# A change to a kernel

A Trainium2 kernel in Tile. Each change is traced through the code before it is run; then its result is given, and at the end why.

## The inputs

The reference program's inputs, by name, type and shape:

~~~text
x: float32 [4, 256, 256]
ctx_1024: float32 [4, 4096, 256]
L0_xattn_Wq1: float32 [256, 512]
L0_xattn_Wk1: float32 [256, 512]
L0_xattn_Wv1: float32 [256, 512]
L0_xattn_Wk2: float32 [256, 512]
L0_xattn_Wv2: float32 [256, 512]
L0_xattn_Wo: float32 [512, 256]
L0_xattn_bo: float32 [256]
L0_attn_ln_w: float32 [256]
L0_attn_ln_b: float32 [256]
L0_attn_r_w1: float32 [256, 128]
L0_attn_r_b1: float32 [128]
L0_attn_r_w2: float32 [128, 1]
L0_attn_r_b2: float32 [1]
L0_attn_Wq: float32 [256, 256]
L0_attn_bq: float32 [256]
L0_attn_Wk: float32 [256, 256]
L0_attn_bk: float32 [256]
L0_attn_Wv: float32 [256, 256]
L0_attn_bv: float32 [256]
L0_attn_Wo: float32 [256, 256]
L0_attn_bo: float32 [256]
L0_attn_in_w: float32 [256, 1024]
L0_attn_conv_w: float32 [512, 4]
L0_attn_conv_b: float32 [512]
L0_attn_xproj_w: float32 [512, 48]
L0_attn_dt_w: float32 [16, 512]
L0_attn_dt_b: float32 [512]
L0_attn_A_log: float32 [512, 16]
L0_attn_Dp: float32 [512]
L0_attn_out_w: float32 [512, 256]
L0_ffn_router_w: float32 [8, 256]
L0_ffn_w_gate: float32 [8, 512, 256]
L0_ffn_w_up: float32 [8, 512, 256]
L0_ffn_w_down: float32 [8, 256, 512]
~~~

## The kernel

This version passes the check below. Parts that the changes do not touch are left out, as marked.

~~~python
from contextlib import ExitStack
import concourse.bass as bass
import concourse.tile as tile
from concourse import mybir
from concourse.masks import make_identity
from concourse._compat import with_exitstack
F32 = mybir.dt.float32
AF = mybir.ActivationFunctionType
ALU = mybir.AluOpType
AX = mybir.AxisListType
PSUM = bass.MemoryType.PSUM
P = 128
B, T, D = 4, 256, 256
S = 4096
NT = B * T // P
KD = D // P
H, HD = 8, 64
INNER = H * HD
NKEY = S + T
AH, AHD = 16, 16
KTOP = T // 4
NBOT = T - KTOP
DIN, DS, DC, DTR = 512, 16, 4, 16
NDT = DIN // P
NSS = B * NBOT
E, HID = 8, 512
NHC = HID // P
EPS = 1e-5
def bc(ap, axis, n):
    ap = ap.unsqueeze(axis)
    shape = list(ap.shape)
    shape[axis] = n
    return ap.to_broadcast(shape)
@with_exitstack
def perceiver_layer(ctx: ExitStack, tc: tile.TileContext, a: dict, out: bass.AP):
    nc = tc.nc
    const = ctx.enter_context(tc.tile_pool(name="const", bufs=1))
    resid = ctx.enter_context(tc.tile_pool(name="resid", bufs=1))
    small = ctx.enter_context(tc.tile_pool(name="small", bufs=2))
    x_sb = resid.tile([P, NT, D], F32, name="x_sb")
    nc.sync.dma_start(out=x_sb, in_=a["x"].rearrange("b (h p) d -> p (b h) d", p=P))
    ident = const.tile([P, P], F32, name="ident")
    make_identity(nc, ident)
    ones = const.tile([P, P], F32, name="ones")
    nc.gpsimd.memset(ones, 1.0)
    eps_t = const.tile([P, 1], F32, name="eps_t")
    nc.gpsimd.memset(eps_t, EPS)
    def row_bc(name):
        t = const.tile([P, D], F32, name=f"{name}_bc")
        nc.scalar.dma_start(out=t, in_=a[name].partition_broadcast(P))
        return t
    def col(pool, name, n):
        t = pool.tile([P, n], F32, name=f"{name}_col")
        nc.scalar.dma_start(out=t, in_=a[name].rearrange("(c p) -> p c", p=P))
        return t
    def rows(pool, name, n, m, q=None):
        t = pool.tile([P, n, m], F32, name=f"{name}_sb")
        (q or nc.scalar).dma_start(out=t, in_=a[name].rearrange("(c p) m -> p c m", p=P))
        return t
    ln_w = row_bc("ln_w")
    ln_b = row_bc("ln_b")
    bv_bc = row_bc("bv")
    abo_bc = row_bc("abo")
    r_w1 = rows(const, "r_w1", KD, P)
    r_w2 = rows(const, "r_w2", 1, 1)
    r_b1 = col(const, "r_b1", 1)
    r_b2 = const.tile([P, 1], F32, name="r_b2_bc")
    nc.scalar.dma_start(out=r_b2, in_=a["r_b2"].partition_broadcast(P))
    def layernorm(dst, src):
        mv = small.tile([P, NT, 2], F32, name="mv")
        for t in range(NT):
            st = small.tile([P, 6], F32, name="st")
            nc.vector.bn_stats(out=st, in_=src[:, t, :])
            nc.vector.bn_aggr(out=mv[:, t, :], in_=st)
        rs = small.tile([P, NT], F32, name="rs")
        nc.scalar.activation(rs, mv[:, :, 1], AF.Sqrt, bias=eps_t)
        nc.vector.reciprocal(rs, rs)
        for t in range(NT):
            nc.vector.tensor_scalar(
                out=dst[:, t, :], in0=src[:, t, :], scalar1=mv[:, t, 0:1],
                scalar2=rs[:, t : t + 1], op0=ALU.subtract, op1=ALU.mult,
            )
    def transpose_tokens(psp, tag, dst, src):
        for c in range(KD):
            for t0 in range(0, NT, 4):
                pt = psp.tile([P, 512], F32, tag=tag, name="ptok")
                for j in range(4):
                    nc.tensor.transpose(
                        pt[:, j * P : (j + 1) * P], src[:, t0 + j, c * P : (c + 1) * P], ident
                    )
                nc.scalar.copy(dst[:, c, t0 * P : (t0 + 4) * P], pt)
    QK = NKEY // 4
    SQ = S // 4
    CK = 512
    NCH = S // CK
    OFF = 149
    PIECES = ((0, 363), (363, 875), (875, QK))
    NHP = H // 2
    NG = B * NHP
    NJ = QK // 32
    with ExitStack() as s1:
        xs = s1.enter_context(tc.tile_pool(name="xs", bufs=1))
        ctp = s1.enter_context(tc.tile_pool(name="xctx", bufs=4))
        wk = s1.enter_context(tc.tile_pool(name="xwk", bufs=2))
        ps_s = s1.enter_context(tc.tile_pool(name="ps_s", bufs=1, space=PSUM))
        ps_o = s1.enter_context(tc.tile_pool(name="ps_o", bufs=1, space=PSUM))
        ps_m = s1.enter_context(tc.tile_pool(name="ps_m", bufs=1, space=PSUM))
        def load_weights(G):
            hp = G % NHP
            t = wk.tile([P, 5, KD, P], F32, tag="wh", name="wh")
            for i, name in enumerate(("wq1", "wk2", "wv2", "wk1", "wv1")):
                nc.sync.dma_start(
                    out=t[:, i],
                    in_=a[name].rearrange("(c p) m -> p c m", p=P)[:, :, hp * P : (hp + 1) * P],
                )
            return t
        def load_ctx(b, g):
            t = ctp.tile([P, KD, CK], F32, tag="ctx", name="ctx")
            nc.sync.dma_start(
                out=t,
                in_=a["ctxT"][b].rearrange("(c p) k -> p c k", p=P)[:, :, g * CK : (g + 1) * CK],
            )
            return t
        weights = {0: load_weights(0)}
        wo = xs.tile([P, NHC, D], F32, name="xwo_sb")
        bo_bc = row_bc("xbo")
        x1T = xs.tile([P, KD, NT * P], F32, name="x1T")
        x1 = wk.tile([P, NT, D], F32, tag="pt0", name="x1")
        layernorm(x1, x_sb)
        transpose_tokens(ps_m, "m", x1T, x1)
        nc.gpsimd.tensor_tensor(x_sb, x_sb, bc(bo_bc, 1, NT), ALU.add)
        dm = xs.tile([P, 32], F32, name="dm")
        nc.vector.tensor_reduce(
            out=dm, in_=ident.rearrange("p (c i) -> p i c", c=4), axis=AX.X, op=ALU.add
        )
        kts, qTs, vts, sus, sps, nbs, pts, pos, aos, lss = ({} for _ in range(10))
        m2s, nms = {}, {}
        def keys_out(G, k0, ps):
            n = ps.shape[1] // 4
            nc.scalar.copy(
                kts[G][:, :, k0 : k0 + n].rearrange("p q (k i) -> p q k i", i=32),
                ps.rearrange("p (k q i) -> p q k i", q=4, i=32),
            )
        def k_chunk(G, g):
            b = G // NHP
            if g == 0:
                kts[G] = wk.tile([P, 4, QK], F32, tag="kt", name="kt")
            ct = load_ctx(b, g)
            ps = ps_m.tile([P, 512], F32, tag="m", name="psk")
            for c in range(KD):
                nc.tensor.matmul(
                    ps, weights[G][:, 1, c, :], ct[:, c, :],
                    start=(c == 0), stop=(c == KD - 1),
                )
            keys_out(G, g * (CK // 4), ps)
        def k_self(G):
            tok = slice(G // NHP * T, (G // NHP + 1) * T)
            ps = ps_m.tile([P, 512], F32, tag="m", name="psks")
            for i, w in ((0, 3), (1, 0)):
                for c in range(KD):
                    nc.tensor.matmul(
                        ps[:, i * T : (i + 1) * T], weights[G][:, w, c, :], x1T[:, c, tok],
                        start=(c == 0), stop=(c == KD - 1),
                    )
            keys_out(G, SQ, ps[:, :T])
            qTs[G] = wk.tile([P, T], F32, tag="qT", name="qT")
            nc.scalar.activation(qTs[G], ps[:, T:], AF.Copy, scale=HD ** -0.5)
        def v_chunk(G, g):
            b = G // NHP
            n = 4 if g < NCH else 2
            v = wk.tile([P, 4, P], F32, tag="v", name="v", bufs=NCH + 1)
            ps = ps_m.tile([P, 512], F32, tag="m", name="psv")
            if g < NCH:
                ct = load_ctx(b, g)
            for i in range(n):
                for c in range(KD):
                    if g < NCH:
                        lhsT, w = ct[:, c, i * P : (i + 1) * P], 2
                    else:
                        lhsT, w = x1T[:, c, b * T + i * P : b * T + (i + 1) * P], 4
                    nc.tensor.matmul(
                        ps[:, i * P : (i + 1) * P], lhsT, weights[G][:, w, c, :],
                        start=(c == 0), stop=(c == KD - 1),
                    )
            nc.scalar.copy(
                v[:, :n, :].rearrange("p k d -> p (k d)"), ps[:, : n * P]
            )
            vts[G, g] = v
        def scores(n):
            G, s = divmod(n, 8)
            sus[n] = [
                ps_s.tile([P, 3 * 512], F32, tag=f"s{j}", name=f"su{j}") for j in range(2)
            ]
            for lo, hi in PIECES:
                for q in range(4):
                    for j in range(2):
                        r = slice(j * HD, (j + 1) * HD)
                        nc.tensor.matmul(
                            sus[n][j][q * 32 : (q + 1) * 32, OFF + lo : OFF + hi],
                            qTs[G][r, s * 32 : (s + 1) * 32], kts[G][r, q, lo:hi],
                            start=True, stop=True,
                        )
        def copy_max(n):
            nms[n] = wk.tile([P, 2], F32, tag="nm", name="nm")
            sps[n] = [
                wk.tile([P, QK], F32, tag=f"sp{j}", name=f"sp{j}") for j in range(2)
            ]
            for j in range(2):
                nc.vector.tensor_scalar(
                    out=sps[n][j], in0=sus[n][j][:, OFF : OFF + QK], scalar1=1.0, scalar2=None,
                    op0=ALU.mult, op1=ALU.max, accum_out=nms[n][:, j : j + 1],
                )
        def stat_turn(n):
            st = sus[n][1][:2, OFF + QK : OFF + QK + P]
            nc.tensor.transpose(st, nms[n], ident)
            m2s[n] = wk.tile([2, 32], F32, tag="m2", name="m2")
            nc.vector.tensor_reduce(
                out=m2s[n], in_=st.rearrange("p (q i) -> p i q", q=4), axis=AX.X, op=ALU.max,
                negate=True,
            )
        def stat_back(n):
            st = sus[n][1][:, OFF + QK + P : OFF + QK + P + 2]
            for q in range(4):
                nc.tensor.matmul(
                    st[q * 32 : (q + 1) * 32, :], m2s[n], ident[:2, :2], start=True, stop=True,
                )
            nbs[n] = wk.tile([P, 2], F32, tag="nb", name="nb")
            nc.vector.tensor_copy(nbs[n], st)
        def exps(n):
            G, s = divmod(n, 8)
            b, hp = divmod(G, NHP)
            if n % 32 == 0:
                lss[b] = wk.tile([P, NHP, 8, 2], F32, tag="ls", name="ls")
            for j in range(2):
                nc.scalar.activation(
                    sps[n][j], sps[n][j], AF.Exp, bias=nbs[n][:, j : j + 1],
                    accum_out=lss[b][:, hp, s, j : j + 1],
                )
        def turn(n, j):
            m, i = divmod(n, 4)
            if i == 0:
                pts[m, j] = wk.tile([P, 4, QK], F32, tag=f"pt{j}", name=f"pt{j}")
            nc.vector.transpose(pts[m, j][:, i, :], sps[n][j])
        def values(m, j0, j1):
            if j0 == 0:
                pos[m] = ps_o.tile([P, P], F32, tag="o", name="po")
            for k in range(j0, j1):
                for j in range(2):
                    nc.tensor.matmul(
                        pos[m][j * HD : (j + 1) * HD, :],
                        vts[m // 2, k // 4][:, k % 4, j * HD : (j + 1) * HD],
                        pts[m, j][:, :, k * 32 : (k + 1) * 32],
                        start=(k == 0), stop=(k == NJ - 1),
                    )
            if j1 == NJ:
                G, half = divmod(m, 2)
                b, hp = divmod(G, NHP)
                if m % 8 == 0:
                    aos[b] = wk.tile([P, NHP, T], F32, tag="ao", name="ao", bufs=1)
                nc.vector.tensor_copy(aos[b][:, hp, half * P : (half + 1) * P], pos[m])
                if m % 8 == 7:
                    later.extend(finish_batch(b))
        def finish_batch(b):
            def sums():
                ps = ps_m.tile([P, 512], F32, tag="m", name="psl")
                nc.tensor.matmul(
                    ps[:32, :64], dm, lss[b].rearrange("p h s j -> p (h s j)"),
                    start=True, stop=True,
                )
                rl = wk.tile([32, NHP, 8, 2], F32, tag="rl", name="rl", bufs=1)
                nc.vector.reciprocal(rl.rearrange("p h s j -> p (h s j)"), ps[:32, :64])
                lss[b] = rl
            def scale(hp):
                dg = wk.tile([32, 2, 8, 32], F32, tag="dg", name="dg", bufs=1)
                for j in range(2):
                    nc.gpsimd.tensor_tensor(
                        dg[:, j], bc(lss[b][:, hp, :, j], 2, 32), bc(dm[:32, :], 1, 8), ALU.mult
                    )
                ps = ps_m.tile([P, 512], F32, tag="m", name="psr")
                for j in range(2):
                    nc.tensor.matmul(
                        ps[j * HD : (j + 1) * HD, :T], ones[:32, :HD],
                        dg[:, j].rearrange("p s i -> p (s i)"), start=True, stop=True,
                    )
                nc.vector.tensor_tensor(aos[b][:, hp, :], aos[b][:, hp, :], ps[:, :T], ALU.mult)
            def project(half):
                ps = ps_m.tile([P, 512], F32, tag="m", name="psx")
                for hp in range(NHP):
                    nc.tensor.matmul(
                        ps[:, :D], aos[b][:, hp, half * P : (half + 1) * P], wo[:, hp, :],
                        start=(hp == 0), stop=(hp == NHP - 1),
                    )
                t = 2 * b + half
                nc.vector.tensor_tensor(x_sb[:, t, :], x_sb[:, t, :], ps[:, :D], ALU.add)
            yield sums
            for hp in range(NHP):
                yield lambda hp=hp: scale(hp)
            for half in range(2):
                yield lambda half=half: project(half)
        later = []
        with tc.manual_schedule():
            for g in range(NCH):
                k_chunk(0, g)
            k_self(0)
            nc.sync.dma_start(out=wo, in_=a["xwo"].rearrange("(c p) m -> p c m", p=P))
            N = 8 * NG
            for n in range(N + 5):
                G, s = divmod(n, 8)
                if n < N:
                    scores(n)
                if 1 <= n <= N:
                    exps(n - 1)
                if n < N:
                    copy_max(n)
                chunks = []
                if s == 0 and G + 1 < NG:
                    weights[G + 1] = load_weights(G + 1)
                    chunks = [lambda: k_chunk(G + 1, 0), lambda: k_chunk(G + 1, 1)]
                elif 1 <= s <= 4 and G < NG:
                    chunks = [lambda: v_chunk(G, 2 * s - 2), lambda: v_chunk(G, 2 * s - 1)]
                    if s == 4:
                        chunks.append(lambda: v_chunk(G, NCH))
                elif s >= 5 and G + 1 < NG:
                    chunks = [
                        lambda: k_chunk(G + 1, 2 * s - 8), lambda: k_chunk(G + 1, 2 * s - 7)
                    ]
                    if s == 7:
                        chunks.append(lambda: k_self(G + 1))
                m, p = divmod(n - 5, 4)
                if n >= 5:
                    values(m, 8 * p, 8 * p + 4)
                if chunks:
                    chunks[0]()
                if n >= 5:
                    values(m, 8 * p + 4, 8 * p + 8 if p < 3 else NJ)
                if n < N:
                    stat_turn(n)
                if 1 <= n <= N:
                    turn(n - 1, 0)
                for f in chunks[1:]:
                    f()
                if n < N:
                    stat_back(n)
                if 1 <= n <= N:
                    turn(n - 1, 1)
                for _ in range(min(2, len(later))):
                    later.pop(0)()
            for f in later:
                f()
    w2p = ctx.enter_context(tc.tile_pool(name="w2p", bufs=1))
    awq = rows(w2p, "awq", KD, D)
    awk = rows(w2p, "awk", KD, D)
    awv = rows(w2p, "awv", KD, D)
    awo = rows(w2p, "awo", KD, D)
    bq = col(w2p, "bq", KD)
    bk = col(w2p, "bk", KD)
    in_w = rows(w2p, "in_w", KD, 2 * DIN)
    out_w = rows(w2p, "out_w", NDT, D)
    conv_w = rows(w2p, "conv_w", NDT, DC)
    conv_b = col(w2p, "conv_b", NDT)
    xproj = rows(w2p, "xproj_w", NDT, DTR + 2 * DS)
    dt_w = w2p.tile([DTR, DIN], F32, name="dt_w_sb")
    nc.scalar.dma_start(out=dt_w, in_=a["dt_w"])
    dt_b = col(w2p, "dt_b", NDT)
    amat = rows(w2p, "A_log", NDT, DS)
    dp = col(w2p, "Dp", NDT)
    nc.scalar.activation(amat, amat, AF.Exp)
    nc.vector.tensor_scalar_mul(amat, amat, -1.0)
    with ExitStack() as s2:
        keep = s2.enter_context(tc.tile_pool(name="keep", bufs=1))
        ps_a = s2.enter_context(tc.tile_pool(name="ps_a", bufs=2, space=PSUM))
        ps_b = s2.enter_context(tc.tile_pool(name="ps_b", bufs=2, space=PSUM))
        ps_y = s2.enter_context(tc.tile_pool(name="ps_y", bufs=2, space=PSUM))
        uT = keep.tile([P, KD, NSS], F32, name="uT")
        aT = keep.tile([P, KD, B * KTOP], F32, name="aT")
        permT = keep.tile([P, NT, T], F32, name="permT")
        dsort = keep.tile([P, NT, D], F32, name="dsort")
        with tc.tile_pool(name="gate", bufs=1) as gp:
            xn = gp.tile([P, NT, D], F32, name="xn")
            layernorm(xn, x_sb)
            nc.gpsimd.tensor_tensor(x_sb, x_sb, xn, ALU.add)
            xn2 = gp.tile([P, NT, D], F32, name="xn2")
            layernorm(xn2, xn)
            nc.vector.tensor_tensor(xn2, xn2, bc(ln_w, 1, NT), ALU.mult)
            nc.vector.tensor_tensor(xn2, xn2, bc(ln_b, 1, NT), ALU.add)
            xnT = gp.tile([P, KD, NT * P], F32, name="xnT")
            transpose_tokens(ps_b, "b", xnT, xn2)
            hT = gp.tile([P, NT * P], F32, name="hT")
            ps = ps_a.tile([P, 2, 512], F32, tag="a", name="psh")
            for n in range(2):
                for c in range(KD):
                    nc.tensor.matmul(
                        ps[:, n, :], r_w1[:, c, :], xnT[:, c, n * 512 : (n + 1) * 512],
                        start=(c == 0), stop=(c == KD - 1),
                    )
            nc.scalar.activation(
                hT.rearrange("p (n m) -> p n m", n=2), ps, AF.Gelu_apprx_tanh, bias=r_b1
            )
            w2b = gp.tile([P, P], F32, name="w2b")
            nc.vector.tensor_copy(w2b, r_w2[:, 0, :].to_broadcast([P, P]))
            srow = gp.tile([P, B, T], F32, name="srow")
            ps = ps_a.tile([P, 2, 512], F32, tag="a", name="pssc")
# ... lines 403 to 406 left out
            nc.vector.tensor_scalar_add(
                srow.rearrange("p b t -> p (b t)"), ps.rearrange("p n m -> p (n m)"), r_b2
            )
            diag = gp.tile([P, NT, P], F32, name="diag")
            nc.vector.tensor_tensor(
                diag, srow.rearrange("p b (h j) -> p (b h) j", h=2), bc(ident, 1, NT), ALU.mult
            )
            scol = gp.tile([P, B, 2], F32, name="scol")
            nc.vector.tensor_reduce(
                out=scol.rearrange("p b h -> p (b h)"), in_=diag, axis=AX.X, op=ALU.add
            )
            rank = gp.tile([P, B, 2], F32, name="rank")
            for h in range(2):
                lower = gp.tile([P, T], F32, tag="lower", name="lower", bufs=2)
                nc.gpsimd.memset(lower, 1.0)
                nc.gpsimd.affine_select(
                    out=lower, in_=lower, compare_op=ALU.is_gt, fill=0.0,
                    base=h * P, pattern=[[-1, T]], channel_multiplier=1,
                )
                sc = bc(scol[:, :, h], 2, T)
                gt = gp.tile([P, B, T], F32, tag="gt", name="gt", bufs=2)
                eq = gp.tile([P, B, T], F32, tag="eq", name="eq", bufs=2)
                nc.vector.tensor_tensor(gt, srow, sc, ALU.is_gt)
                nc.vector.tensor_tensor(eq, srow, sc, ALU.is_equal)
                nc.vector.tensor_tensor(eq, eq, bc(lower, 1, B), ALU.mult)
                nc.vector.tensor_tensor(gt, gt, eq, ALU.add)
                nc.vector.tensor_reduce(out=rank[:, :, h], in_=gt, axis=AX.X, op=ALU.add)
            top = gp.tile([P, B, 2], F32, name="top")
            nc.vector.tensor_scalar(
                out=top, in0=rank, scalar1=float(KTOP), scalar2=None, op0=ALU.is_lt
            )
            tri = gp.tile([P, P], F32, name="tri")
            nc.gpsimd.affine_select(
                out=tri, in_=ones, compare_op=ALU.is_gt, fill=0.0, base=0,
                pattern=[[1, P]], channel_multiplier=-1,
            )
            ps = ps_b.tile([P, 512], F32, tag="b", name="psn")
# ... lines 444 to 447 left out
            cnt = gp.tile([P, B, 2], F32, name="cnt")
            nc.vector.tensor_copy(cnt.rearrange("p b h -> p (b h)"), ps[:, 0:NT])
            nc.vector.tensor_tensor(cnt[:, :, 1], cnt[:, :, 1], ps[:, NT : NT + B], ALU.add)
            tokid = gp.tile([P, B, 2], F32, name="tokid")
            nc.gpsimd.iota(
                tokid, pattern=[[0, B], [P, 2]], base=0, channel_multiplier=1,
                allow_small_or_imprecise_dtypes=True,
            )
            low = gp.tile([P, B, 2], F32, name="low")
            nc.vector.tensor_tensor(low, tokid, cnt, ALU.subtract)
            pos = gp.tile([P, B, 2], F32, name="pos")
            nc.vector.tensor_scalar_add(pos, cnt, float(NBOT))
            nc.vector.tensor_tensor(pos, pos, low, ALU.subtract)
            nc.vector.tensor_tensor(pos, pos, top, ALU.mult)
            nc.vector.tensor_tensor(pos, pos, low, ALU.add)
            posid = gp.tile([P, T], F32, name="posid")
            nc.gpsimd.iota(
                posid, pattern=[[1, T]], base=0, channel_multiplier=0,
                allow_small_or_imprecise_dtypes=True,
            )
            perm = gp.tile([P, NT, T], F32, name="perm")
            nc.vector.tensor_tensor(
                perm, bc(posid, 1, NT), bc(pos.rearrange("p b h -> p (b h)"), 2, T), ALU.is_equal
            )
            for b in range(B):
                ps = ps_b.tile([P, 512], F32, tag="b", name="psg")
# ... lines 474 to 481 left out
                nc.vector.tensor_copy(uT[:, :, b * NBOT : (b + 1) * NBOT], v[:, :, :NBOT])
                nc.scalar.copy(aT[:, :, b * KTOP : (b + 1) * KTOP], v[:, :, NBOT:])
                pt = ps_b.tile([P, 512], F32, tag="b", name="pspt")
                for q in range(2):
                    for h in range(2):
                        nc.tensor.transpose(
                            pt[:, q * T + h * P : q * T + (h + 1) * P],
                            perm[:, 2 * b + h, q * P : (q + 1) * P], ident,
                        )
                nc.scalar.copy(
                    permT[:, 2 * b : 2 * b + 2, :].rearrange("p q t -> p (q t)"), pt
                )
        with tc.tile_pool(name="att", bufs=1) as ap_, tc.tile_pool(name="att2", bufs=2) as ap2:
            hm1 = ap_.tile([P, 8], F32, name="hm1")
            hmask = ap_.tile([P, 8], F32, name="hmask")
            nc.gpsimd.affine_select(
                out=hm1, in_=ones[:, :8], compare_op=ALU.is_ge, fill=0.0, base=0,
                pattern=[[-AHD, 8]], channel_multiplier=1,
            )
            nc.gpsimd.affine_select(
                out=hmask, in_=hm1, compare_op=ALU.is_gt, fill=0.0, base=AHD,
                pattern=[[AHD, 8]], channel_multiplier=-1,
            )
            qa = ap_.tile([P, KD, T], F32, name="qa")
            ka = ap_.tile([P, KD, T], F32, name="ka")
            for dst, wt, bias, s in ((qa, awq, bq, AHD ** -0.5), (ka, awk, bk, 1.0)):
                ps = ps_b.tile([P, 512], F32, tag="b", name="psqk")
# ... lines 509 to 514 left out
                for m in range(KD):
                    nc.vector.tensor_scalar(
                        out=dst[:, m, :], in0=ps[:, m * T : (m + 1) * T],
                        scalar1=bias[:, m : m + 1], scalar2=s, op0=ALU.add, op1=ALU.mult,
                    )
            vbd = []
            for b in range(B):
                v = ap_.tile([P, AH // 2, 2, AHD], F32, name=f"vbd{b}")
                nc.gpsimd.memset(v, 0.0)
                ps = ps_b.tile([P, 512], F32, tag="b", name="psva")
                for j in range(2):
                    r = slice(j * KTOP, (j + 1) * KTOP)
                    for c in range(KD):
                        nc.tensor.matmul(
# ... lines 529 to 531 left out
                for j in range(2):
                    r = slice(j * KTOP, (j + 1) * KTOP)
                    nc.vector.tensor_tensor(
                        v[r, :, j, :],
                        ps[r, :D].rearrange("p (a j d) -> p a j d", j=2, d=AHD)[:, :, j, :],
                        bv_bc[r, :].rearrange("p (a j d) -> p a j d", j=2, d=AHD)[:, :, j, :],
                        ALU.add,
                    )
                vbd.append(v)
            for bp in range(B // 2):
                ps = ps_a.tile([P, 2, 512], F32, tag="a", name="psas")
                for j in range(2):
                    b = 2 * bp + j
                    for m in range(KD):
                        kbd = ap2.tile([P, 8, KTOP], F32, tag="kbd", name="kbd")
                        nc.vector.tensor_tensor(
                            kbd, bc(ka[:, m, b * KTOP : (b + 1) * KTOP], 1, 8),
                            bc(hmask, 2, KTOP), ALU.mult,
                        )
                        nc.tensor.matmul(
# ... lines 552 to 556 left out
                mx = ap2.tile([P, AH], F32, name="amx")
                nc.vector.tensor_reduce(out=mx, in_=sv, axis=AX.X, op=ALU.max)
                pa = ap2.tile([P, AH, KTOP], F32, name="pa")
                nc.vector.tensor_tensor(pa, sv, bc(mx, 2, KTOP), ALU.subtract)
                nc.scalar.activation(pa, pa, AF.Exp)
                sm = ap2.tile([P, AH], F32, name="asm")
                nc.vector.tensor_reduce(out=sm, in_=pa, axis=AX.X, op=ALU.add)
                nc.vector.reciprocal(sm, sm)
                pt = ps_a.tile([P, 2, 512], F32, tag="a", name="psat")
                paf = pa.rearrange("p h k -> p (h k)")
                for i in range(AH // 2):
                    nc.tensor.transpose(
                        pt[:, i // 4, (i % 4) * P : (i % 4 + 1) * P],
                        paf[:, i * P : (i + 1) * P], ident,
                    )
                paT = ap2.tile([P, AH // 2, P], F32, name="paT")
# ... lines 573 to 575 left out
                po = ps_b.tile([P, 512], F32, tag="b", name="psao")
# ... lines 577 to 584 left out
                oa = ap2.tile([P, AH, AHD], F32, name="oa")
# ... lines 586 to 589 left out
                pt = ps_b.tile([P, 512], F32, tag="b", name="psoT")
# ... lines 591 to 594 left out
                oaT = ap2.tile([P, KD, P], F32, name="oaT")
                nc.scalar.copy(oaT.rearrange("p c q -> p (c q)"), pt[:, : KD * P])
                for j in range(2):
                    b = 2 * bp + j
                    pd = ps_b.tile([P, 512], F32, tag="b", name="psad")
# ... lines 600 to 608 left out
        with ExitStack() as s3:
            sp = s3.enter_context(tc.tile_pool(name="ssm", bufs=1))
            xc = sp.tile([P, NDT, NSS], F32, name="xc")
            zs = sp.tile([P, NDT, NSS], F32, name="zs")
            delta = sp.tile([P, NDT, NSS], F32, name="delta")
            projT = sp.tile([DTR + 2 * DS, NSS], F32, name="projT")
            sel = sp.tile([DTR + 2 * DS, 2 * DS, P], F32, name="sel")
# ... lines 616 to 620 left out
            HS = NSS // 2
            def halves(t):
                return t.rearrange("p (n m) -> p n m", n=2)
            with tc.tile_pool(name="pre", bufs=2) as pre:
                def in_proj(m):
                    ps = ps_a.tile([P, 2, 512], F32, tag="a", name="psin")
                    for n in range(2):
                        for c in range(KD):
                            nc.tensor.matmul(
                                ps[:, n, :HS], in_w[:, c, m * P : (m + 1) * P],
                                uT[:, c, n * HS : (n + 1) * HS],
                                start=(c == 0), stop=(c == KD - 1),
                            )
                    return ps
                for m in range(NDT):
                    ps = in_proj(m)
                    xi = pre.tile([P, B, DC - 1 + NBOT], F32, name="xi")
# ... lines 638 to 642 left out
                    acc = pre.tile([P, B, NBOT], F32, name="acc")
# ... lines 644 to 658 left out
                ps = ps_a.tile([P, 2, 512], F32, tag="a", name="pspr")
# ... lines 660 to 667 left out
                ev = pre.tile([P, NDT, NSS], F32, name="ev", bufs=1)
                for m in range(NDT):
                    ps = ps_a.tile([P, 2, 512], F32, tag="a", name="psdt")
# ... lines 671 to 685 left out
            bcp = s3.enter_context(tc.tile_pool(name="bcp", bufs=1))
            grp = s3.enter_context(tc.tile_pool(name="grp", bufs=2))
            SG = 4
            for bh in range(2):
                cols = slice(bh * HS, (bh + 1) * HS)
                bcs = []
                for o, name in ((0, "bb"), (DS, "cb")):
                    t = bcp.tile([P, DS, HS], F32, name=name)
                    for s in range(0, DS, 2):
                        ps = ps_a.tile([P, 2, 512], F32, tag="a", name="psbc")
# ... lines 696 to 703 left out
                for m in range(NDT):
                    du = grp.tile([P, HS], F32, name="du")
                    nc.vector.tensor_tensor(du, delta[:, m, cols], xc[:, m, cols], ALU.mult)
                    py = ps_y.tile([P, 512], F32, tag="y", name="py")
                    for s0 in range(0, DS, SG):
                        da = grp.tile([P, SG, HS], F32, name="da")
# ... lines 710 to 717 left out
                        db = grp.tile([P, SG, HS], F32, name="db")
# ... lines 719 to 721 left out
                        hs = grp.tile([P, SG, HS], F32, name="hs")
# ... lines 723 to 734 left out
                    yv = grp.tile([P, HS], F32, name="yv", bufs=1)
# ... lines 736 to 740 left out
                for b in (2 * bh, 2 * bh + 1):
                    for q, n in ((0, P), (1, NBOT - P)):
                        pd = ps_b.tile([P, 512], F32, tag="b", name="pssd")
# ... lines 744 to 750 left out
                    for h in range(2):
                        pd = ps_b.tile([P, 512], F32, tag="b", name="psback")
# ... lines 753 to 760 left out
    with ExitStack() as s4:
        fp = s4.enter_context(tc.tile_pool(name="ffn", bufs=1))
        fw = s4.enter_context(tc.tile_pool(name="ffw", bufs=3))
        fk = s4.enter_context(tc.tile_pool(name="ffk", bufs=3))
        ps_g = s4.enter_context(tc.tile_pool(name="ps_g", bufs=2, space=PSUM))
        ps_u = s4.enter_context(tc.tile_pool(name="ps_u", bufs=2, space=PSUM))
        ps_d = s4.enter_context(tc.tile_pool(name="ps_d", bufs=3, space=PSUM))
        def load_expert(e):
            ts = []
            for name, n, m in (("gateT", KD, HID), ("upT", KD, HID), ("downT", NHC, D)):
                t = fw.tile([P, n, m], F32, tag=name, name=name)
                nc.sync.dma_start(out=t, in_=a[name][e].rearrange("(c p) m -> p c m", p=P))
                ts.append(t)
            return ts
        experts = [load_expert(0)]
        routerT = rows(fp, "routerT", KD, E, nc.sync)
        x4T = fp.tile([P, KD, NT * P], F32, name="x4T")
        x4 = fp.tile([P, NT, D], F32, name="x4")
        layernorm(x4, x_sb)
        transpose_tokens(ps_d, "d", x4T, x4)
        lg = fp.tile([P, NT, E], F32, name="lg")
        ps = ps_d.tile([P, 512], F32, tag="d", name="pslg")
# ... lines 783 to 789 left out
        before = fp.tile([P, E, E], F32, name="before")
# ... lines 791 to 795 left out
        comb = fp.tile([P, NT, E], F32, name="comb")
        rk = fp.tile([P, NT, E], F32, name="rk")
        for t in range(NT):
            gt = fk.tile([P, E, E], F32, name="gt8")
            eq = fk.tile([P, E, E], F32, name="eq8")
# ... lines 801 to 807 left out
        mx = fp.tile([P, NT], F32, name="fmx")
# ... lines 809 to 812 left out
        sm = fp.tile([P, NT], F32, name="fsm")
# ... lines 814 to 817 left out
        for e in range(E):
# ... lines 819 to 821 left out
            hT = fp.tile([P, NHC, NT * P], F32, tag="hT", name="hTe", bufs=2)
            for n in range(2):
                nn = slice(n * 512, (n + 1) * 512)
                for m in range(NHC):
                    pg = ps_g.tile([P, 512], F32, tag="g", name="pg")
                    pu = ps_u.tile([P, 512], F32, tag="u", name="pu")
# ... lines 828 to 833 left out
                    sg = fk.tile([P, 512], F32, name="sg")
                    nc.scalar.activation(sg, pg, AF.Silu)
                    nc.vector.tensor_tensor(hT[:, m, nn], sg, pu, ALU.mult)
            for t in range(NT):
                pd = ps_d.tile([P, 512], F32, tag="d", name="pde")
# ... lines 839 to 847 left out
                if e == E - 1:
                    nc.sync.dma_start(out=outr[:, t, :], in_=x_sb[:, t, :])
def _layout(i):
    x, f = "L0_xattn_", "L0_attn_"
    r = {
# ... lines 853 to 868 left out
def kernel(**inputs):
# ... lines 870 to 874 left out
    for name, v in _layout({k: np.asarray(v) for k, v in inputs.items()}).items():
        v = np.ascontiguousarray(v)
        arrays[f"in_{name}"] = v
        args[name] = nc.dram_tensor(
            f"in_{name}", v.shape, mybir.dt.from_np(v.dtype), kind="ExternalInput"
        ).ap()
    out = nc.dram_tensor("out", (B, T, D), F32, kind="ExternalOutput").ap()
# ... lines 882 to 885 left out
~~~

## The check

Each version is built for the chip and then run in the instruction-level simulator with its race detector on. The run must end, and the outputs must be finite and agree with the reference within bounds. A version can fail by a data race, a semaphore race, a deadlock, NaN or inf, wrong values, a read of memory that it has not written, or a refusal by the build. The simulator fills memory that was never written with NaN and refuses most reads of bytes that still belong to an earlier tile. Tile gives a tile its slot at its first write; tiles of one tag take their slots in the order in which the code first writes them, while other ready work may be reordered; a deadlock over slots is found when the kernel is built.

## Change 1, to the kernel above

~~~diff
--- before.py
+++ after.py
@@ -38,7 +38,6 @@
     resid = ctx.enter_context(tc.tile_pool(name="resid", bufs=1))
     small = ctx.enter_context(tc.tile_pool(name="small", bufs=2))
     x_sb = resid.tile([P, NT, D], F32, name="x_sb")
-    nc.sync.dma_start(out=x_sb, in_=a["x"].rearrange("b (h p) d -> p (b h) d", p=P))
     ident = const.tile([P, P], F32, name="ident")
     make_identity(nc, ident)
     ones = const.tile([P, P], F32, name="ones")
@@ -57,25 +56,26 @@
         t = pool.tile([P, n, m], F32, name=f"{name}_sb")
         (q or nc.scalar).dma_start(out=t, in_=a[name].rearrange("(c p) m -> p c m", p=P))
         return t
-    ln_w = row_bc("ln_w")
-    ln_b = row_bc("ln_b")
-    bv_bc = row_bc("bv")
-    abo_bc = row_bc("abo")
-    r_w1 = rows(const, "r_w1", KD, P)
-    r_w2 = rows(const, "r_w2", 1, 1)
-    r_b1 = col(const, "r_b1", 1)
-    r_b2 = const.tile([P, 1], F32, name="r_b2_bc")
-    nc.scalar.dma_start(out=r_b2, in_=a["r_b2"].partition_broadcast(P))
+    cs = {}
+    def load_rows():
+        for name in ("ln_w", "ln_b", "bv", "abo"):
+            cs[name] = row_bc(name)
+        cs["r_w1"] = rows(const, "r_w1", KD, P)
+        cs["r_w2"] = rows(const, "r_w2", 1, 1)
+        cs["r_b1"] = col(const, "r_b1", 1)
+        t = cs["r_b2"] = const.tile([P, 1], F32, name="r_b2_bc")
+        nc.scalar.dma_start(out=t, in_=a["r_b2"].partition_broadcast(P))
     def layernorm(dst, src):
-        mv = small.tile([P, NT, 2], F32, name="mv")
-        for t in range(NT):
+        n = src.shape[1]
+        mv = small.tile([P, n, 2], F32, name=f"mv{n}")
+        for t in range(n):
             st = small.tile([P, 6], F32, name="st")
             nc.vector.bn_stats(out=st, in_=src[:, t, :])
             nc.vector.bn_aggr(out=mv[:, t, :], in_=st)
-        rs = small.tile([P, NT], F32, name="rs")
+        rs = small.tile([P, n], F32, name=f"rs{n}")
         nc.scalar.activation(rs, mv[:, :, 1], AF.Sqrt, bias=eps_t)
         nc.vector.reciprocal(rs, rs)
-        for t in range(NT):
+        for t in range(n):
             nc.vector.tensor_scalar(
                 out=dst[:, t, :], in0=src[:, t, :], scalar1=mv[:, t, 0:1],
                 scalar2=rs[:, t : t + 1], op0=ALU.subtract, op1=ALU.mult,
@@ -103,8 +103,7 @@
         ctp = s1.enter_context(tc.tile_pool(name="xctx", bufs=4))
         wk = s1.enter_context(tc.tile_pool(name="xwk", bufs=2))
         ps_s = s1.enter_context(tc.tile_pool(name="ps_s", bufs=1, space=PSUM))
-        ps_o = s1.enter_context(tc.tile_pool(name="ps_o", bufs=1, space=PSUM))
-        ps_m = s1.enter_context(tc.tile_pool(name="ps_m", bufs=1, space=PSUM))
+        ps_m = s1.enter_context(tc.tile_pool(name="ps_m", bufs=2, space=PSUM))
         def load_weights(G):
             hp = G % NHP
             t = wk.tile([P, 5, KD, P], F32, tag="wh", name="wh")
@@ -122,17 +121,35 @@
             )
             return t
         weights = {0: load_weights(0)}
+        for b in range(B):
+            nc.scalar.dma_start(
+                out=x_sb[:, 2 * b : 2 * b + 2, :],
+                in_=a["x"][b].rearrange("(h p) d -> p h d", p=P),
+            )
+        bo_bc = row_bc("xbo")
         wo = xs.tile([P, NHC, D], F32, name="xwo_sb")
-        bo_bc = row_bc("xbo")
-        x1T = xs.tile([P, KD, NT * P], F32, name="x1T")
-        x1 = wk.tile([P, NT, D], F32, tag="pt0", name="x1")
-        layernorm(x1, x_sb)
-        transpose_tokens(ps_m, "m", x1T, x1)
-        nc.gpsimd.tensor_tensor(x_sb, x_sb, bc(bo_bc, 1, NT), ALU.add)
+        nc.scalar.dma_start(out=wo, in_=a["xwo"].rearrange("(c p) m -> p c m", p=P))
+        load_rows()
         dm = xs.tile([P, 32], F32, name="dm")
         nc.vector.tensor_reduce(
             out=dm, in_=ident.rearrange("p (c i) -> p i c", c=4), axis=AX.X, op=ALU.add
         )
+        x1Ts, x1s = {}, {}
+        def norm(b):
+            x1s[b] = wk.tile([P, 2, D], F32, tag="x1", name="x1", bufs=1)
+            xb = x_sb[:, 2 * b : 2 * b + 2, :]
+            layernorm(x1s[b], xb)
+            nc.gpsimd.tensor_tensor(xb, xb, bc(bo_bc, 1, 2), ALU.add)
+        def turn_x(b):
+            x1Ts[b] = wk.tile([P, KD, T], F32, tag="x1T", name="x1T")
+            ps = ps_m.tile([P, 512], F32, tag="m", name="psx1")
+            for c in range(KD):
+                for h in range(2):
+                    nc.tensor.transpose(
+                        ps[:, c * T + h * P : c * T + (h + 1) * P],
+                        x1s[b][:, h, c * P : (c + 1) * P], ident,
+                    )
+            nc.scalar.copy(x1Ts[b].rearrange("p c t -> p (c t)"), ps)
         kts, qTs, vts, sus, sps, nbs, pts, pos, aos, lss = ({} for _ in range(10))
         m2s, nms = {}, {}
         def keys_out(G, k0, ps):
@@ -143,7 +160,7 @@
             )
         def k_chunk(G, g):
             b = G // NHP
-            if g == 0:
+            if G not in kts:
                 kts[G] = wk.tile([P, 4, QK], F32, tag="kt", name="kt")
             ct = load_ctx(b, g)
             ps = ps_m.tile([P, 512], F32, tag="m", name="psk")
@@ -154,12 +171,14 @@
                 )
             keys_out(G, g * (CK // 4), ps)
         def k_self(G):
-            tok = slice(G // NHP * T, (G // NHP + 1) * T)
+            x1T = x1Ts[G // NHP]
+            if G not in kts:
+                kts[G] = wk.tile([P, 4, QK], F32, tag="kt", name="kt")
             ps = ps_m.tile([P, 512], F32, tag="m", name="psks")
             for i, w in ((0, 3), (1, 0)):
                 for c in range(KD):
                     nc.tensor.matmul(
-                        ps[:, i * T : (i + 1) * T], weights[G][:, w, c, :], x1T[:, c, tok],
+                        ps[:, i * T : (i + 1) * T], weights[G][:, w, c, :], x1T[:, c, :],
                         start=(c == 0), stop=(c == KD - 1),
                     )
             keys_out(G, SQ, ps[:, :T])
@@ -177,7 +196,7 @@
                     if g < NCH:
                         lhsT, w = ct[:, c, i * P : (i + 1) * P], 2
                     else:
-                        lhsT, w = x1T[:, c, b * T + i * P : b * T + (i + 1) * P], 4
+                        lhsT, w = x1Ts[b][:, c, i * P : (i + 1) * P], 4
                     nc.tensor.matmul(
                         ps[:, i * P : (i + 1) * P], lhsT, weights[G][:, w, c, :],
                         start=(c == 0), stop=(c == KD - 1),
@@ -239,11 +258,11 @@
         def turn(n, j):
             m, i = divmod(n, 4)
             if i == 0:
-                pts[m, j] = wk.tile([P, 4, QK], F32, tag=f"pt{j}", name=f"pt{j}")
+                pts[m, j] = wk.tile([P, 4, QK], F32, tag=f"pt{j}", name=f"pt{j}", bufs=1)
             nc.vector.transpose(pts[m, j][:, i, :], sps[n][j])
         def values(m, j0, j1):
             if j0 == 0:
-                pos[m] = ps_o.tile([P, P], F32, tag="o", name="po")
+                pos[m] = ps_m.tile([P, P], F32, tag="m", name="po")
             for k in range(j0, j1):
                 for j in range(2):
                     nc.tensor.matmul(
@@ -257,7 +276,7 @@
                 b, hp = divmod(G, NHP)
                 if m % 8 == 0:
                     aos[b] = wk.tile([P, NHP, T], F32, tag="ao", name="ao", bufs=1)
-                nc.vector.tensor_copy(aos[b][:, hp, half * P : (half + 1) * P], pos[m])
+                nc.scalar.copy(aos[b][:, hp, half * P : (half + 1) * P], pos[m])
                 if m % 8 == 7:
                     later.extend(finish_batch(b))
         def finish_batch(b):
@@ -299,54 +318,73 @@
                 yield lambda half=half: project(half)
         later = []
         with tc.manual_schedule():
-            for g in range(NCH):
+            k_chunk(0, 0)
+            norm(0)
+            for g in range(1, NCH):
                 k_chunk(0, g)
+                if g == 4:
+                    turn_x(0)
             k_self(0)
-            nc.sync.dma_start(out=wo, in_=a["xwo"].rearrange("(c p) m -> p c m", p=P))
             N = 8 * NG
-            for n in range(N + 5):
+            for n in range(N + 2):
                 G, s = divmod(n, 8)
-                if n < N:
+                new, old = n < N, 1 <= n <= N
+                pieces = []
+                if s % 4 == 1:
+                    m = n // 4 - 1
+                    if m >= 0:
+                        pieces = [
+                            lambda i=i: values(m, i, min(i + 12, NJ)) for i in range(0, NJ, 12)
+                        ]
+                elif 2 <= s <= 4 and G < NG:
+                    pieces = [
+                        lambda g=g: v_chunk(G, g) for g in range(3 * s - 6, 3 * s - 3)
+                    ]
+                elif G + 1 < NG:
+                    if s == 0:
+                        weights[G + 1] = load_weights(G + 1)
+                    i = {0: 0, 6: 1, 7: 2}[s]
+                    pieces = [
+                        lambda g=g: k_chunk(G + 1, g - 1) if g else k_self(G + 1)
+                        for g in range(3 * i, 3 * i + 3)
+                    ]
+                pieces = [f for f in pieces] + [lambda: None] * (3 - len(pieces))
+                if new:
                     scores(n)
-                if 1 <= n <= N:
+                if old:
                     exps(n - 1)
-                if n < N:
+                if new:
                     copy_max(n)
-                chunks = []
-                if s == 0 and G + 1 < NG:
-                    weights[G + 1] = load_weights(G + 1)
-                    chunks = [lambda: k_chunk(G + 1, 0), lambda: k_chunk(G + 1, 1)]
-                elif 1 <= s <= 4 and G < NG:
-                    chunks = [lambda: v_chunk(G, 2 * s - 2), lambda: v_chunk(G, 2 * s - 1)]
-                    if s == 4:
-                        chunks.append(lambda: v_chunk(G, NCH))
-                elif s >= 5 and G + 1 < NG:
-                    chunks = [
-                        lambda: k_chunk(G + 1, 2 * s - 8), lambda: k_chunk(G + 1, 2 * s - 7)
-                    ]
-                    if s == 7:
-                        chunks.append(lambda: k_self(G + 1))
-                m, p = divmod(n - 5, 4)
-                if n >= 5:
-                    values(m, 8 * p, 8 * p + 4)
-                if chunks:
-                    chunks[0]()
-                if n >= 5:
-                    values(m, 8 * p + 4, 8 * p + 8 if p < 3 else NJ)
-                if n < N:
+                pieces[0]()
+                if s % 4 != 1:
+                    pieces[1]()
+                    if old:
+                        turn(n - 1, 0)
+                if new:
                     stat_turn(n)
-                if 1 <= n <= N:
-                    turn(n - 1, 0)
-                for f in chunks[1:]:
-                    f()
-                if n < N:
+                if s % 4 == 1:
+                    pieces[1]()
+                elif old:
+                    turn(n - 1, 1)
+                if s % 4 != 1:
+                    pieces[2]()
+                if new:
                     stat_back(n)
-                if 1 <= n <= N:
-                    turn(n - 1, 1)
-                for _ in range(min(2, len(later))):
+                if s % 4 == 1:
+                    pieces[2]()
+                    if old:
+                        turn(n - 1, 0)
+                        turn(n - 1, 1)
+                if n % 32 == 8 and n + 32 < N:
+                    norm(n // 32 + 1)
+                if n % 32 == 10 and n + 32 < N:
+                    turn_x(n // 32 + 1)
+                if later:
                     later.pop(0)()
             for f in later:
                 f()
+    ln_w, ln_b, bv_bc, abo_bc = (cs[k] for k in ("ln_w", "ln_b", "bv", "abo"))
+    r_w1, r_w2, r_b1, r_b2 = (cs[k] for k in ("r_w1", "r_w2", "r_b1", "r_b2"))
     w2p = ctx.enter_context(tc.tile_pool(name="w2p", bufs=1))
     awq = rows(w2p, "awq", KD, D)
     awk = rows(w2p, "awk", KD, D)
~~~

### Trace

1. Hunks in order.
   - The `x_sb` load moves to four `nc.scalar` DMAs, one per batch.
   - The row loads move into `load_rows()`, results kept in `cs`.
   - `layernorm` takes `n = src.shape[1]`; its tags become `mv{n}` and `rs{n}`.
   - `ps_o` goes; `ps_m` gets `bufs=2`.
   - `wo` is loaded before the schedule, on the ACT queue.
   - `x1T` and `x1` become per-batch tiles (`x1T` two slots, `x1` one) through `norm(b)` and `turn_x(b)`.
   - `kt` is created by whichever of `k_self` and `k_chunk` comes first.
   - `pt0`/`pt1` drop to one slot each; `po` moves to tag `m`; the `aos` copy moves from Vector to Scalar.
   - The main loop is rewritten: 130 trips, three `pieces`, and one `later.pop(0)()` per trip instead of two.
   - After the schedule, `ln_w` to `r_b2` are rebound from `cs`.

2. PSUM. `ps_s` has two tags of 3*512 fp32, that is 6 KiB or three banks each, so six. `ps_m` with two one-bank slots gives eight. The Trainium skill's PSUM page gives eight banks per partition, so it fits. `po` is 128 fp32 columns in a one-bank slot. Its two `j` groups sit in partitions 0-63 and 64-127, different quadrants, so one `start` does not clear the other's bits.

3. SBUF. `pt0`/`pt1` each lose one slot of 4*1088*4 = 17408 bytes, and `x1T` falls from 8 KiB to 2*2 KiB. `x1` adds 2 KiB. The total shrinks.

4. New names and moved reads. `x_sb[:, 2*b : 2*b+2, :]` from `a["x"][b]` viewed as "p h d" covers all eight token tiles over b = 0..3. `bo_bc` and `wo` are written before `norm(0)` and `project`. `eps_t` is set earlier. `load_rows()` fills all eight `cs` keys before they are rebound. In `turn_x`, columns `c*T + h*P` run 0..511, all written before the copy. The Scalar read of PSUM in the new `aos` copy and the GpSimd add on SBUF are legal.

5. Does each batch's `x1T` exist in time? `turn_x(0)` runs at g == 4, before `k_self(0)`. `norm(1)` is at n = 8 and `turn_x(1)` at n = 10; the first use is `k_self(4)` at G = 3, s = 0, n = 24. `x1Ts[0]` is last read by `v_chunk(3, 8)` at n = 28, and its slot is taken again by `x1Ts[2]` at n = 42. `x1Ts[3]` comes at n = 74, after batch 1's last use at n = 60. In `norm`, the bias is added after the layernorm reads, and `project` of a batch comes later still.

6. Which pieces run? `NJ = 1088 // 32 = 34`, so `range(0, NJ, 12)` gives 0, 12, 24: three pieces, the last ending at 34. At s = 2, 3, 4 the v chunks are 0-2, 3-5, 6-8. At s = 0, 6, 7 the keys are self with 0, 1, then 2-4, then 5-7. At n = 128 the list is empty and padded; at n = 129, m = 31 finishes. The lambdas that read `m` and `G` late are called in their own trip. Coverage is complete.

7. Are the single `pt` slots safe? `values(m)` runs at n = 4m+5. `turn(4m+3)` was at n = 4m+4. The tile for m+1 is first written by `turn(4m+4, 0)` in trip 4m+5, where s % 4 == 1 puts both turns after `pieces[2]()`. All reads are issued first, so this suspicion closes.

8. Remaining slots in written order.
   - `v`, nine slots: `v_chunk(G, 0)` is at n = 8G+2, the last reader `values(2G-1)` at 8G+1.
   - `kt` and `qT`: `k_self(G+1)` at n = 8G follows `scores(8G-1)`.
   - `sp`: `turn(n-2, 1)` is in trip n-1, before `copy_max(n)`.
   - `wh`: loaded at n = 8G, last use of G-1 at 8(G-1)+4.
   - `s0`/`s1`: `stat_back(n-1)` precedes `scores(n)`.
   - `m`: nothing else takes the tag between the three `values` pieces.

   None of these asks for a slot before its old reader is written.

9. `ao` is a remaining tag: `wk.tile([P, NHP, T], F32, tag="ao", name="ao", bufs=1)`. Is batch 0's tile finished when batch 1's is first written? Batch 0 ends with m = 7, so n // 4 = 8 and n = 33. There `later.extend(finish_batch(b))` adds seven items: `sums`, four `scale`, two `project`. With `if later: later.pop(0)()` once per trip:
   - n = 33: `sums`
   - n = 34, 35, 36: `scale(0)`, `scale(1)`, `scale(2)`
   - n = 37: `scale(3)`
   - n = 38: `project(0)`
   - n = 39: `project(1)`

   Batch 1 begins with m = 8, so n = 37. Its third piece, `values(8, 24, 34)`, meets `if m % 8 == 0` and issues `nc.scalar.copy(aos[b][:, hp, ...], pos[m])`, the first write of `aos[1]`. That stands before the pop in trip 37, and `scale(3)`, `project(0)` and `project(1)` all still access `aos[0]`.

10. The old spacing for comparison: m = 7 ended at n = 36 and two pops a trip finished by n = 39, while m = 8 ended at n = 40. The new loop finishes the projection at n = 39 but wants the slot at n = 37. The order has inverted.

11. Can work proceed around the blocked copy? The block is under `with tc.manual_schedule():`, taken here as keeping each engine's written order. The Trainium skill states that ScalarE and VectorE queues are strict FIFO and that matmuls start and complete in program order. The ACT copy waits for `aos[0]` to be released. Behind it on ACT are `exps(37)` and every `keys_out`. `po` for m = 8 holds one `m` slot, since its only reader is that copy. `psr` of `scale(3)` uses the other and frees it through Vector. In trip 38 (s = 6), `k_chunk(5, 2)` takes that slot, and its copy-out sits behind the blocked ACT copy. `k_chunk(5, 3)` then has no slot, so PE stops there. The matmuls of `project(0)` and `project(1)` lie behind it on PE.

12. The cycle is closed: ACT copy into `aos[1]`, release of `aos[0]`, `project` on PE, an `m` slot, `keys_out` on ACT behind the copy. It involves no timing; it follows from the written order and repeats at n = 69 and n = 101.

13. Weighing. The space, the indices, the x loads, the per-batch normalisation and the other tags traced close. No race or unwritten read was found. The one fault is the single-slot `ao` tile, requested two trips before its last old reader. If written order is kept in the schedule block it holds on every run, and the forecast is a deadlock over slots, most likely found when the kernel is built. The residual doubt is whether the scheduler may pull the projection forward.

Verdict before the run: it deadlocks (chance of passing: 5 in 100).

### Result

The version deadlocked.

~~~text
DeadlockException: Deadlock detected!
Tile ao_3397 (needed by I-3398, InstTensorCopy from kernel.py::279) is waiting for a slot of tag 'ao' (without tag= or offset=, a tile's tag is its name) of pool 'xwk' (bufs=1); all of that tag's slots are held by ao_669.
Tile psk_3451 (needed by I-3452, InstMatmult from kernel.py::168) is waiting for a slot of tag 'm' of pool 'ps_m' (bufs=2); all of that tag's slots are held by po_3319, psk_3445.
Tile ctx_3528 (needed by I-3529, InstDMACopy from kernel.py::118) is waiting for a slot of tag 'ctx' (without tag= or offset=, a tile's tag is its name) of pool 'xctx' (bufs=4); all of that tag's slots are held by ctx_3449, ctx_3460, ctx_3511, ctx_3517.
If the tiles on a line above must be live at the same time, raise bufs= for their tag or give some of them another tag.
  line 920, in kernel: with tile.TileContext(nc) as tc:
~~~

## Trying a fix

Steps 9, 11 and 12 found this: `ao_3397`, first written by I-3398, is `aos[1]`, and `ao_669` is `aos[0]`. The slots held by `po_3319` and `psk_3445` block `psk_3451`; the `ctx` line follows from that. Two live batches need two `ao` slots.

~~~diff
--- before.py
+++ after.py
@@ -276,5 +276,5 @@
                 b, hp = divmod(G, NHP)
                 if m % 8 == 0:
-                    aos[b] = wk.tile([P, NHP, T], F32, tag="ao", name="ao", bufs=1)
+                    aos[b] = wk.tile([P, NHP, T], F32, tag="ao", name="ao")
                 nc.scalar.copy(aos[b][:, hp, half * P : (half + 1) * P], pos[m])
                 if m % 8 == 7:
~~~

The pool default gives `ao` two slots, so `aos[1]` is written at n = 37 while `aos[0]` is used until n = 39; `aos[2]` asks at n = 69. The slot adds 4096 bytes per partition, against 34816 freed by `pt0` and `pt1`. `ls`, `rl` and `dg` keep their order. The remaining risk is a second fault behind the deadlock, such as a race or a hidden slot wait; none shows in the printed order. Chance of passing: 91 in 100.

The patched version passed the check.

The run confirms that a second `ao` slot removes the deadlock and that no second fault stood behind it; the patched version was not run on a chip. The patch cures the fault for the check and adds no order: the copy into `aos[1]` can precede the last `project` calls of `aos[0]`. It gives up 4096 bytes per partition and no part of the change. No other place needs mending.

## Why change 1 failed

The rule is that a tile gets its slot at its first write, and a tag with one slot serves it only after the old tile's last use. It comes from the stated slot behaviour, and the message shows it at work on tag `ao`. The wait could not end, because the last uses of `aos[0]`, in `project`, stood behind a key chunk whose `m` slot would be freed only by work written after the waiting copy. Before the change, the queue finished in trip 39 and m = 8 ended in trip 40, so one slot was enough.

On a chip. The build stops while the instructions are being ordered, so no program exists and nothing reaches a chip.

The trace in hindsight. Step 9 decided it: seven items from trip 33, one a trip, against a first write of the new `ao` in trip 37. Step 11 also foresaw the second line of the message, a key chunk left without an `m` slot beside the held `po`.

Step 11 rested on a guess, "taken here as keeping each engine's written order". The result fits it and settles step 13's doubt about pulling the projection forward: the build stopped. The repeats at n = 69 and n = 101 in step 12 were not observed. The slot claims of step 8 hold in the patched version, which keeps those tags.

To carry over. When a change alters how fast a queue of deferred work drains, when it is filled, or when the next tiles are first written, list the trip of the last use of each tile that the queue uses. Compare it with the trip, and the place within it, of the first write that needs the slot again: the next tile of the tag with one slot, the second next with two if the tag's tiles have their last uses in the order of their first writes. If the last use comes later, check whether it can still be reached while that first write waits.
